# PSUM bank budget reworked: packed score buffers for both query tiles, one bank for the PV product, set-up sums moved to match

A Trainium2 kernel in raw Bass, reviewed for correctness before it was run.

## The reference

~~~python
import numpy as np
import jax
import jax.numpy as jnp
def _softmax(x, axis=-1):
    return jax.nn.softmax(x, axis=axis)
def _gelu(x):
    return jax.nn.gelu(x, approximate=True)
def _silu(x):
    return jax.nn.silu(x)
def _sigmoid(x):
    return jax.nn.sigmoid(x)
def _layernorm(x, axis=-1, eps=1e-05):
    m = jnp.mean(x, axis=axis, keepdims=True)
    v = jnp.var(x, axis=axis, keepdims=True)
    return (x - m) / jnp.sqrt(v + eps)
def _scatter_add(tgt, idx, src, axis=0):
    return tgt.at[idx].add(src)
def _segment_sum(src, seg, n):
    return jax.ops.segment_sum(src, seg, n)
kernel_name = 'mk_flamingo_gated_d1_seqx_r2_a74418'
def setup_inputs(seed: int=0):
    np.random.seed(seed)
    _w = jnp.asarray
    def _rec_inputs():
        import jax
        import jax.numpy as jnp
        _rk = jax.random.key(seed)
        x = 7.22e-05 + 1 * jax.random.normal(jax.random.fold_in(_rk, 1), (8, 224, 512), jnp.float32)
        _lenS = 224 - jax.random.randint(jax.random.fold_in(_rk, 7), (8,), 0, max(1, 224 // 4) + 1, jnp.int32)
        _lenS2 = 750 - jax.random.randint(jax.random.fold_in(_rk, 8), (8,), 0, max(1, 750 // 4) + 1, jnp.int32)
        _ctx_1024P = jax.random.normal(jax.random.fold_in(_rk, 11), (8, 16, 512), jnp.float32)
        _ctx_1024c = jax.random.dirichlet(jax.random.fold_in(_rk, 511), 0.3 * jnp.ones((16,), jnp.float32), (8, 750))
        _ctx_1024t = jnp.einsum('bsk,bkd->bsd', _ctx_1024c, _ctx_1024P)
        _ctx_1024t = _ctx_1024t * jax.lax.rsqrt(jnp.mean(jnp.square(_ctx_1024t)) + 1e-12) * 0.953939
        ctx_1024 = 4.13588e-05 + 0.999923 * (_ctx_1024t + 0.3 * jax.random.normal(jax.random.fold_in(_rk, 611), (8, 750, 512), jnp.float32))
        _g = jax.random.normal(jax.random.fold_in(_rk, 9001), (2, 1), jnp.float32)
        _g = jnp.sign(_g) * jnp.maximum(jnp.abs(_g), 1.0) + (_g == 0) * 1.0
        g_xattn = _g[0]
        g_ffn = _g[1]
        return (x, ctx_1024, g_xattn, g_ffn)
    x, ctx_1024, g_xattn, g_ffn = _rec_inputs()
    def _L0_xattn_setup():
        import jax, jax.numpy as jnp
        import numpy as np
        DIM = 512
        NUM_HEADS = 16
        HEAD_DIM = DIM // NUM_HEADS
        SCALE = HEAD_DIM ** (-0.5)
        def layer_norm(x, gamma, beta, eps=1e-05):
            mu = jnp.mean(x, axis=-1, keepdims=True)
            var = jnp.var(x, axis=-1, keepdims=True)
            return (x - mu) * jax.lax.rsqrt(var + eps) * gamma + beta
        key = jax.random.key(seed)
        ks = jax.random.split(key, 12)
        B, Nq, Nk, D = (4, 1024, 1024, DIM)
        s = D ** (-0.5)
        return {'query': jax.random.normal(ks[0], (B, Nq, D), jnp.float32), 'context': jax.random.normal(ks[1], (B, Nk, D), jnp.float32), 'Wq': jax.random.normal(ks[2], (D, D), jnp.float32) * s, 'bq': jnp.zeros((D,), jnp.float32), 'Wk': jax.random.normal(ks[3], (D, D), jnp.float32) * s, 'bk': jnp.zeros((D,), jnp.float32), 'Wv': jax.random.normal(ks[4], (D, D), jnp.float32) * s, 'bv': jnp.zeros((D,), jnp.float32), 'Wo': jax.random.normal(ks[5], (D, D), jnp.float32) * s, 'bo': jnp.zeros((D,), jnp.float32), 'gq': jnp.ones((D,), jnp.float32), 'betq': jnp.zeros((D,), jnp.float32), 'gkv': jnp.ones((D,), jnp.float32), 'betkv': jnp.zeros((D,), jnp.float32)}
    _L0_xattn_all = _L0_xattn_setup()
    _L0_xattn_in = {k: v for k, v in _L0_xattn_all.items() if k in ('Wq', 'bq', 'Wk', 'bk', 'Wv', 'bv', 'Wo', 'bo', 'gq', 'betq', 'gkv', 'betkv')}
    del _L0_xattn_all
    def _L0_ffn_setup():
        import jax, jax.numpy as jnp
        import numpy as np
        EPS = 1e-05
        def _quantize(W):
            gamma = jnp.mean(jnp.abs(W))
            return jnp.clip(jnp.round(W / (gamma + EPS)), -1.0, 1.0)
        key = jax.random.key(seed)
        k_x, k_w1, k_b1, k_w2, k_b2 = jax.random.split(key, 5)
        n_embd = 512
        d_ff = 4 * n_embd
        B, S = (4, 2048)
        bound1 = 1.0 / np.sqrt(n_embd)
        bound2 = 1.0 / np.sqrt(d_ff)
        x = jax.random.normal(k_x, (B, S, n_embd), dtype=jnp.float32)
        W1 = jax.random.uniform(k_w1, (d_ff, n_embd), jnp.float32, -bound1, bound1)
        b1 = jax.random.uniform(k_b1, (d_ff,), jnp.float32, -bound1, bound1)
        W2 = jax.random.uniform(k_w2, (n_embd, d_ff), jnp.float32, -bound2, bound2)
        b2 = jax.random.uniform(k_b2, (n_embd,), jnp.float32, -bound2, bound2)
        return {'x': x, 'W1': W1, 'b1': b1, 'W2': W2, 'b2': b2}
    _L0_ffn_all = _L0_ffn_setup()
    _L0_ffn_in = {k: v for k, v in _L0_ffn_all.items() if k in ('W1', 'b1', 'W2', 'b2')}
    del _L0_ffn_all
    return {'x': x, 'ctx_1024': ctx_1024, 'g_xattn': g_xattn, 'g_ffn': g_ffn, 'L0_xattn_Wq': _L0_xattn_in['Wq'], 'L0_xattn_bq': _L0_xattn_in['bq'], 'L0_xattn_Wk': _L0_xattn_in['Wk'], 'L0_xattn_bk': _L0_xattn_in['bk'], 'L0_xattn_Wv': _L0_xattn_in['Wv'], 'L0_xattn_bv': _L0_xattn_in['bv'], 'L0_xattn_Wo': _L0_xattn_in['Wo'], 'L0_xattn_bo': _L0_xattn_in['bo'], 'L0_xattn_gq': _L0_xattn_in['gq'], 'L0_xattn_betq': _L0_xattn_in['betq'], 'L0_xattn_gkv': _L0_xattn_in['gkv'], 'L0_xattn_betkv': _L0_xattn_in['betkv'], 'L0_ffn_W1': _L0_ffn_in['W1'], 'L0_ffn_b1': _L0_ffn_in['b1'], 'L0_ffn_W2': _L0_ffn_in['W2'], 'L0_ffn_b2': _L0_ffn_in['b2']}
def reference(x, ctx_1024, g_xattn, g_ffn, L0_xattn_Wq, L0_xattn_bq, L0_xattn_Wk, L0_xattn_bk, L0_xattn_Wv, L0_xattn_bv, L0_xattn_Wo, L0_xattn_bo, L0_xattn_gq, L0_xattn_betq, L0_xattn_gkv, L0_xattn_betkv, L0_ffn_W1, L0_ffn_b1, L0_ffn_W2, L0_ffn_b2):
    import jax
    import jax.numpy as jnp
    def _L0_xattn_ref(query, context, Wq, bq, Wk, bk, Wv, bv, Wo, bo, gq, betq, gkv, betkv):
        import jax, jax.numpy as jnp
        import numpy as np
        DIM = 512
        NUM_HEADS = 16
        HEAD_DIM = DIM // NUM_HEADS
        SCALE = HEAD_DIM ** (-0.5)
        def layer_norm(x, gamma, beta, eps=1e-05):
            mu = jnp.mean(x, axis=-1, keepdims=True)
            var = jnp.var(x, axis=-1, keepdims=True)
            return (x - mu) * jax.lax.rsqrt(var + eps) * gamma + beta
        B, Nq, D = query.shape
        H, Hd = (NUM_HEADS, HEAD_DIM)
        q = layer_norm(query, gq, betq)
        c = layer_norm(context, gkv, betkv)
        Q = (q @ Wq + bq).reshape(B, Nq, H, Hd).transpose(0, 2, 1, 3)
        K = (c @ Wk + bk).reshape(B, -1, H, Hd).transpose(0, 2, 1, 3)
        V = (c @ Wv + bv).reshape(B, -1, H, Hd).transpose(0, 2, 1, 3)
        attn = jnp.einsum('bhqd,bhkd->bhqk', Q, K) * SCALE
        attn = jax.nn.softmax(attn, axis=-1)
        out = jnp.einsum('bhqk,bhkd->bhqd', attn, V)
        out = out.transpose(0, 2, 1, 3).reshape(B, Nq, D)
        return out @ Wo + bo
    def _L0_ffn_ref(x, W1, b1, W2, b2):
        import jax, jax.numpy as jnp
        import numpy as np
        EPS = 1e-05
        def _quantize(W):
            gamma = jnp.mean(jnp.abs(W))
            return jnp.clip(jnp.round(W / (gamma + EPS)), -1.0, 1.0)
        Wq1 = _quantize(W1)
        Wq2 = _quantize(W2)
        h = jax.nn.relu(jnp.einsum('bsd,fd->bsf', x, Wq1) + b1)
        out = jnp.einsum('bsf,df->bsd', h, Wq2) + b2
        return out
    x = x + jnp.tanh(g_xattn[0]) * _L0_xattn_ref(_layernorm(x, axis=-1), ctx_1024, L0_xattn_Wq, L0_xattn_bq, L0_xattn_Wk, L0_xattn_bk, L0_xattn_Wv, L0_xattn_bv, L0_xattn_Wo, L0_xattn_bo, L0_xattn_gq, L0_xattn_betq, L0_xattn_gkv, L0_xattn_betkv)
    x = x + jnp.tanh(g_ffn[0]) * _L0_ffn_ref(_layernorm(x, axis=-1), L0_ffn_W1, L0_ffn_b1, L0_ffn_W2, L0_ffn_b2)
    return x
_drawn_inputs = setup_inputs
def setup_inputs(seed=0):
    import zlib
    import numpy as np
    out = dict(_drawn_inputs(seed))
    spreads = {'L0_xattn_bq': (0.0, 0.722),
     'L0_xattn_bk': (0.0, 2.0),
     'L0_xattn_bv': (0.0, 0.1),
     'L0_xattn_bo': (0.0, 0.1),
     'L0_xattn_gq': (1.0, 0.6),
     'L0_xattn_betq': (0.0, 0.734),
     'L0_xattn_gkv': (1.0, 0.2),
     'L0_xattn_betkv': (0.0, 0.1)}
    factors = {'L0_ffn_b1': 47.852, 'L0_ffn_b2': 64.0}
    for name, (base, spread) in spreads.items():
        noise = np.random.default_rng([zlib.crc32(name.encode()), seed]).standard_normal(out[name].shape)
        drawn = base * np.exp(spread * noise) if base else spread * noise
        out[name] = jnp.asarray(drawn.astype(out[name].dtype))
    for name, factor in factors.items():
        out[name] = (out[name] * factor).astype(out[name].dtype)
    return out
~~~

## The kernel before

This version passed the check below.

Parts that the change does not touch are left out, as marked.

~~~python
from contextlib import ExitStack
import concourse.bass as bass
from concourse import mybir
ALU = mybir.AluOpType
ACT = mybir.ActivationFunctionType
AX = mybir.AxisListType
F32 = mybir.dt.float32
F16 = mybir.dt.float16
F8 = mybir.dt.float8e4
P = 128
B, NQ, NK, D = 8, 224, 750, 512
H, HD = 16, 32
F = 2048
DC = D // P
FC = F // P
KT, KR = 6, 125
K16 = KR // 16 * 16
KH = NK // 2
QSTART = (0, NQ - P)
QNEW = (0, 2 * P - NQ)
EPS = 1e-5
SPLIT_ROWS = 3 * HD
MAX_END = SPLIT_ROWS + 2
STACK_ROWS = MAX_END + 1
VW = HD + 1
Z_SCALE, W_SCALE, Y_SCALE = 16.0, 64.0, 4.0
QK_SCALE, V_SCALE, M_SCALE = 4.0, 16.0, 16.0
PSUM_TO_QK = QK_SCALE / (Z_SCALE * W_SCALE)
PSUM_TO_V = V_SCALE / (Z_SCALE * W_SCALE)
PSUM_TO_O = 1.0 / (V_SCALE * W_SCALE)
EXP_SCALE = HD ** -0.5 / (QK_SCALE * QK_SCALE)
SHIFT = 47.0
PIECES = 16
PIECE_RING = 3
NORM = ("stat", "rstd", "norm", "cx", "xx")
PREP = ("q", "k", "v")
FINISH = ("divide", "ot", "bias", "op", "rstd2", "norm2", "yt", "bias2", "f1", "f2")
FILL_KINDS = ("cx", "xx", "q", "k", "v", "mr", "ot", "op", "yt", "f1", "f2")
SLOT_WORK = [
# ... lines 40 to 56 left out
OPEN, FIRST, SECOND, INNER = (0, 0, 0, 1), (0, 1, 0, 1), (1, 1, 0, 1), (1, 1, 1, 1)
THIRD_LAST, SECOND_LAST, LAST = (1, 1, 1, 0), (1, 0, 1, 0), (0, 0, 1, 0)
ORDER = [OPEN, FIRST, SECOND] + [INNER] * (B - 3) + [THIRD_LAST, SECOND_LAST, LAST]
SET_UP = ("gain", "weight", "bias_sum", "bias_ready", "load_pieces", "piece_sum", "tot", "bo_sum",
          "threshold", "ternary", "reload")
OPEN_WORK = [
# ... lines 63 to 70 left out
FIRST_WORK = [
# ... lines 72 to 89 left out
SECOND_WORK = [
# ... lines 91 to 110 left out
SECOND_LAST_WORK = [
# ... lines 112 to 128 left out
LAST_WORK = [
# ... lines 130 to 133 left out
WORK = {OPEN: OPEN_WORK + [[]] * (H - 1), FIRST: FIRST_WORK, SECOND: SECOND_WORK,
# ... lines 135 to 154 left out
def gated_block(nc, x, ctx_in, w_q, w_k, w_v, w_o, w1t, w2t, cols, bo, b2, g_x, g_f, out):
    with ExitStack() as ctx:
        def sb(name, shape, dt):
            return ctx.enter_context(nc.sbuf_tensor(name, shape, dt))
        def sem(name):
            return ctx.enter_context(nc.semaphore(name))
# ... lines 161 to 163 left out
        ctx_raw = sb("ctx_raw", [P, KT, D], F32)
        kh = sb("k_stage_hi", [P, DC, NK], F16)
        kl = sb("k_stage_lo", [P, DC, NK], F16)
        qk_full = sb("qk_full", [P, 2, 2 * NQ], F32)
        ctx_t = [sb(f"ctx_t_{part}", [P, DC, NK], F16) for part in ("hi", "lo")]
        x_t = [sb(f"x_t_{part}", [P, DC, NQ], F16) for part in ("hi", "lo")]
        qh = sb("q_stage_hi", [P, DC, NQ], F16)
        ql = sb("q_stage_lo", [P, DC, NQ], F16)
        v_stage = sb("v_stage", [P, KT, H, 2, VW], F16)
        v_flat = sb("v_now", [P, KT * H * 2 * VW], F16)
        v_now = v_flat[:, :].rearrange("p (i h s d) -> p i h s d", i=KT, h=H, s=2)
        k_flat = sb("k_stack", [P, H * NK], F16)
        k_stack = k_flat[:, :].rearrange("p (h n) -> p h n", h=H)
        q_stack = sb("q_stack", [P, H, NQ], F16)
        p_full = sb("p_full", [P, 2, 2 * NQ], F32)
# ... lines 179 to 187 left out
        xb = sb("x_residual", [P, 2, D], F32)
        o_sum = sb("o_sum", [P, 2, H, VW], F32)
        yo = sb("rows_to_turn", [P, 2, D], F32)
        bo_row = sb("bo_row", [P, D], F32)
        b2_row = sb("b2_row", [P, D], F32)
        ident = sb("ident", [P, P], F32)
        ident16 = sb("ident16", [P, P], F16)
        ones = sb("ones", [P, P], F32)
        col = sb("columns", [P, 44], F32)
        g2 = sb("gates", [P, 2], F32)
# ... lines 198 to 206 left out
        mv2 = sb("mean_var2", [P, 2, 2], F32)
        r2 = sb("rstd2", [P, 5, 2], F32)
        minus_m = sb("minus_m", [48, H * NK // 48], F16)
        minus_half = sb("minus_half", [P, 8], F32)
        mx = sb("row_max", [P, H, 2], F32)
        mhl = sb("row_max_parts", [P, H, 2, 2], F16)
        rden = sb("rden", [P, 2, H], F32)
        abs_sum = sb("abs_sum", [P, PIECES], F32)
        abs_tot = sb("abs_tot", [P, 2], F32)
        thr = sb("thresholds", [P, 4], F32)
        raw = {"k": k_flat[:, 0:2 * DC * D], "v": k_flat[:, 2 * DC * D:4 * DC * D],
               "q": v_flat[:, 0:2 * DC * D], "o": p_flat[:, 0:2 * DC * D]}
        raw = {n: a.bitcast(F32).rearrange("p (c n) -> p c n", c=DC) for n, a in raw.items()}
        piece = h_flat[:, 0:PIECE_RING * 2048].bitcast(F32).rearrange("p (r n) -> p r n", r=PIECE_RING)
        above, below = (yo[:, j, :].bitcast(F16) for j in range(2))
        bias_rows = q_stack[0:1, :, :].rearrange("p h n -> p (h n)")[:, 0:2 * 12 * P].bitcast(F32)
        bv_wide = o_sum[:, :, :, :].rearrange("p a b c -> p (a b c)")[:, 0:DC * P]
        bv_wide = bv_wide.rearrange("p (c n) -> p c n", c=DC)
        ps_score = ctx.enter_context(nc.psum_tensor("ps_score", [P, 2, 512], F32))
        ps_exp = ctx.enter_context(nc.psum_tensor("ps_exp", [P, 2, 512], F32))
        ps_pv = ctx.enter_context(nc.psum_tensor("ps_pv", [P, 2, 512], F32))
        ps_fill = ctx.enter_context(nc.psum_tensor("ps_fill", [P, 2, 512], F32))
        ps_bias = [ps_pv[0:1, 0, :], ps_pv[0:1, 1, :], ps_score[0:1, 0, :]]
        ctx_loaded, x_loaded, xb_loaded = sem("ctx_loaded"), sem("x_loaded"), sem("xb_loaded")
        kq_landed = [sem(f"kq_landed{c}") for c in range(DC)]
        v_landed = [sem(f"v_landed{c}") for c in range(DC)]
        out_stored = sem("out_stored")
        w_loaded = {n: sem(f"w{n}_loaded") for n in "qkvo"}
        small_loaded = sem("small_loaded")
        piece_loaded = [sem(f"piece_loaded{r}") for r in range(PIECE_RING)]
        piece_summed, piece_done = sem("piece_summed"), sem("piece_done")
        piece_compared = sem("piece_compared")
        consts, rows_set = sem("consts"), sem("rows_set")
        gate_ready, gains_ready = sem("gate_ready"), sem("gains_ready")
        bias_row_ready, bias_turned = sem("bias_row_ready"), sem("bias_turned")
        w_hi, w_split = sem("w_hi"), sem("w_split")
        bias_sums, bias_step, wide_ready = sem("bias_sums"), sem("bias_step"), sem("wide_ready")
        bo_sums, bo_step = sem("bo_sums"), sem("bo_step")
        tot_ready, tot_all, thr_step = sem("tot_ready"), sem("tot_all"), sem("thr_step")
        fill_ready = sem("fill_ready")
        scores_ready, max_taken = sem("scores_ready"), sem("max_taken")
        max_hi, max_split = sem("max_hi"), sem("max_split")
        shift_rows = sem("shift_rows")
        logits_ready, exp_done, p_split = sem("logits_ready"), sem("exp_done"), sem("p_split")
        pv_done, o_taken = sem("pv_done"), sem("o_taken")
        o_recip, o_normed = sem("o_recip"), sem("o_normed")
        stats1_step, stats1, rstd1_step = sem("stats1_step"), sem("stats1"), sem("rstd1_step")
# ... lines 254 to 266 left out
        FREED = {"cx": (ctx_split, 6, 0), "xx": (x_split, 2, 0), "q": (qk_lifted, 10, 0),
# ... lines 268 to 273 left out
        def freed(kind, i, b):
            s, per_batch, first = FREED[kind]
            return s, batch_of(kind, i, b) * per_batch + (first + max(i, 0) + 1)
        block = ctx.enter_context(nc.Block())
        def iterations(body):
            for b in range(B + 1):
# ... lines 280 to 283 left out
        def _(sp):
# ... lines 285 to 291 left out
            def copy_kq(g):
                for part, (ks, qs) in enumerate(((kh, qh), (kh, ql), (kl, qh))):
                    for stack, stage in ((q_stack, qs), (k_stack, ks)):
                        sp.dma_start(stack[HD * part:HD * part + HD, 4 * g:4 * g + 4, :],
                                     stage[HD * g:HD * g + HD, :, :]).then_inc(kq_landed[g], 16)
# ... lines 297 to 299 left out
            def body(b, stages):
                attend, prep, finish, norm = stages
                n = b + 1
                if finish:
                    sp.wait_ge(out_stored, b * 32)
                    load_x(b - 1, xb, xb_loaded)
                if norm and stages != OPEN:
                    sp.wait_ge(ctx_split, n * 6 + 6)
                    load_ctx(n + 1)
# ... lines 309 to 334 left out
            for a, b_ in ((col[:, :], cols), (g2[:, 0:1], g_x.partition_broadcast(P)),
                          (g2[:, 1:2], g_f.partition_broadcast(P)),
                          (bo_row[:, :], bo.partition_broadcast(P)), (b2_row[:, :], b2.partition_broadcast(P))):
                sp.dma_start(a, b_).then_inc(small_loaded, 16)
            for name, w in (("q", w_q), ("k", w_k), ("v", w_v), ("o", w_o)):
                sp.dma_start(raw[name], w.rearrange("(c p) n -> p c n", p=P)).then_inc(w_loaded[name], 16)
            sp.wait_ge(bias_row_ready, 3)
            sp.dma_start(bias[:, :], bias_rows).then_inc(bias_turned, 16)
            sp.wait_ge(w_split, 3 * DC)
            sp.wait_ge(consts, 8)
            for row in range(SPLIT_ROWS, STACK_ROWS):
                sp.dma_start(k_flat[row:row + 1, :], minus_m[:, :]).then_inc(rows_set, 16)
            body(-1, FIRST)
# ... lines 348 to 355 left out
                src = w2t[(k16 - 8) * 2 * P:(k16 - 7) * 2 * P, :].rearrange("(c p) n -> p c n", p=P)
                dst = piece[:, k % PIECE_RING, :].rearrange("p (c n) -> p c n", c=2)
            eng.dma_start(dst, src).then_inc(piece_loaded[k % PIECE_RING], 16)
        @block.tensor
        def _(pe):
            def three(out_ap, left, right, order=((0, 0), (0, 1), (1, 0)), chunks=DC, ready=None):
                n = 0
                for c in range(chunks):
                    if ready:
                        ready(c)
                    for a, b_ in order:
                        last = pe.matmul(out_ap, left(a, c), right(b_, c), start=(n == 0),
                                         stop=(n == chunks * len(order) - 1))
                        n += 1
                return last
            def score(n, h, t):
                if t == 0 and h % 4 == 0:
                    pe.wait_ge(kq_landed[h // 4], n * 96 + 96)
                if not (n == 0 and h + t == 0):
                    pe.wait_ge(max_taken, n * 32 + (2 * h + t))
                for half in range(2):
                    last = pe.matmul(ps_score[:, half, 0:KH],
                                     q_stack[0:SPLIT_ROWS, h, QSTART[t]:QSTART[t] + P],
                                     k_stack[0:SPLIT_ROWS, h, half * KH:half * KH + KH],
                                     start=True, stop=True)
                last.then_inc(scores_ready, 1)
            def expo(b, h, u):
                if u == 0 and h % 2 == 0:
                    pe.wait_ge(shift_rows, b * 8 + (h // 2 + 1))
                if not (b * 48 + 3 * h + u < 2):
                    pe.wait_ge(exp_done, b * 48 + (3 * h + u - 1))
                for kt in (2 * u, 2 * u + 1):
                    last = pe.matmul(ps_exp[0:KR, (3 * h + u) % 2, (kt % 2) * NQ:(kt % 2) * NQ + NQ],
                                     k_stack[0:STACK_ROWS, h, kt * KR:kt * KR + KR],
                                     q_stack[0:STACK_ROWS, h, :], start=True, stop=True)
                last.then_inc(logits_ready, 1)
            def pv(b, h):
                if h % 4 == 0:
                    pe.wait_ge(v_landed[h // 4], b * 16 + 16)
                pe.wait_ge(p_split, b * 48 + (3 * h + 3))
                if not (b * 16 + h < 2):
                    pe.wait_ge(o_taken, b * 16 + (h - 1))
                for t in range(2):
                    for kt in range(KT):
                        for part in (ph, pl):
                            q0 = (kt % 2) * NQ + QSTART[t]
                            last = pe.matmul(
                                ps_pv[:, h % 2, t * 2 * VW:(t + 1) * 2 * VW],
                                part[0:KR, 3 * (h % 2) + kt // 2, q0:q0 + P],
                                v_now[0:KR, kt, h].rearrange("p a b -> p (a b)"),
                                start=(kt == 0 and part is ph), stop=(kt == KT - 1 and part is pl))
                last.then_inc(pv_done, 1)
            def turn(rows, bank, src, size=P):
                for c in range(DC):
                    last = pe.transpose(ps_fill[:, bank, c * size:(c + 1) * size],
                                        src[0:rows, c * P:(c + 1) * P], ident[0:rows, 0:rows])
                return last
            def fill(kind, i, b, bank):
                n, p_ = b + 1, b - 1
                if kind == "cx":
                    pe.wait_ge(ctx_normed, (b + 2) * 6 + (i + 1))
                    last = turn(KR, bank, ctx_raw[:, i, :], KR)
                elif kind == "xx":
                    pe.wait_ge(x_normed, (b + 2) * 2 + (i + 1))
                    last = turn(P, bank, xq[:, i, :])
                elif kind == "q":
# ... lines 422 to 429 left out
                elif kind == "k":
                    if i == 0:
                        pe.wait_ge(ctx_split, n * 6 + 6)
                        if b == -1:
                            pe.wait_ge(w_split, 2 * DC)
                    m, r = slice((i // 2) * P, (i // 2 + 1) * P), slice((i % 2) * KH, (i % 2 + 1) * KH)
                    last = three(ps_fill[:, bank, 0:KH], lambda a, c: whl["k"][a][:, c, m],
                                 lambda a, c: ctx_t[a][:, c, r])
                elif kind == "v":
                    if i == 0 and b == -1:
                        pe.wait_ge(w_split, 3 * DC)
                    r = slice(i * KR, (i + 1) * KR)
                    last = three(ps_fill[0:KR, bank, :], lambda a, c: ctx_t[a][:, c, r],
                                 lambda a, c: whl["v"][a][:, c, :])
                elif kind == "mr":
                    m, nb = (i, b) if i > 0 else (0, n)
                    pe.wait_ge(max_split, nb * 8 + (m + 1))
                    for h in (2 * m, 2 * m + 1):
                        for t in range(2):
                            frm, to = q_cols(t)
                            last = pe.matmul(
                                ps_fill[SPLIT_ROWS:MAX_END, bank, (h % 2) * NQ + to.start:(h % 2) * NQ + to.stop],
                                mhl[:, h, t, :], ident16[:, frm], start=True, stop=True,
                                tile_position=(0, SPLIT_ROWS))
                elif kind == "ot":
                    pe.wait_ge(o_normed, p_ * 2 + (i + 1))
# ... lines 456 to 477 left out
                    t, w = i // 2, slice((i % 2) * 256, (i % 2 + 1) * 256)
                    r = slice(QSTART[t], QSTART[t] + P)
                    last = three(ps_fill[:, bank, 0:256], lambda a, c: (hh, hl)[a][:, c, r],
                                 lambda a, c: w2q[:, c, w], order=((0, 0), (1, 0)), chunks=FC,
                                 ready=ready if i == 0 else None)
                last.then_inc(fill_ready, 1)
            def bias_sum(j):
                name, beta = (("q", 16), ("k", 24), ("v", 24))[j]
                if j == 0:
                    pe.wait_ge(small_loaded, 80)
                pe.wait_ge(w_loaded[name], 16)
                for c in range(DC):
                    last = pe.matmul(ps_bias[j], col[:, beta + c:beta + c + 1], raw[name][:, c, :],
                                     start=(c == 0), stop=(c == DC - 1))
                last.then_inc(bias_sums, 1)
            def bo_sum():
                pe.wait_ge(wide_ready, DC)
                for c in range(DC):
                    last = pe.matmul(ps_pv[:, 1, :], bv_wide[:, c, :], raw["o"][:, c, :],
                                     start=(c == 0), stop=(c == DC - 1))
                last.then_inc(bo_sums, 1)
            def threshold():
                pe.wait_ge(tot_ready, 2)
                pe.matmul(ps_pv[:, 0, 0:2], ones[:, :], abs_tot[:, :], start=True, stop=True).then_inc(tot_all, 1)
            def before(stages):
                return ORDER[ORDER.index(stages) - 1]
            def body(b, stages):
                done = []
                if stages != OPEN:
                    last_two = fill_list(before(stages))[-2:] + (fill_list(INNER)[-2:] if stages == INNER else [])
                    for s, value in {freed(*f, b - 1)[0].name: freed(*f, b - 1) for f in last_two}.values():
                        pe.wait_ge(s, value)
                for slot in range(H):
                    for kind, i in slot_steps(slot, *stages):
                        if kind == "score":
                            h = (slot + 4) % H
                            score(b + 1 if slot >= 12 else b, h, i)
                        elif kind == "expo":
                            expo(b, slot, i)
                        elif kind == "pv":
                            pv(b if slot else b - 1, i)
                        elif kind == "bias_sum":
# ... lines 520 to 535 left out
            pe.wait_ge(thr_step, 1)
            pe.wait_ge(bo_step, 2)
            pe.wait_ge(rows_set, 16 * (STACK_ROWS - SPLIT_ROWS))
            iterations(body)
        @block.scalar
        def _(act):
            def expo(b, h, u):
                k = 3 * h + u
                act.wait_ge(logits_ready, b * 48 + (k + 1))
                if not (b * 48 + k < 2):
                    act.wait_ge(p_split, b * 48 + (k - 1))
                if u == 0 and not (b * 16 + h < 2):
                    act.wait_ge(pv_done, b * 16 + (h - 1))
                unit = 3 * (h % 2) + u
# ... lines 550 to 553 left out
            def fill(kind, i, b, bank, ready):
# ... lines 555 to 568 left out
                elif kind == "q":
                    if b == -1 and i == 0:
                        act.wait_ge(bias_step, 3)
                    if not (b == -1):
# ... lines 573 to 619 left out
            def weight_hi(k):
# ... lines 621 to 626 left out
                at += 0 if name == "o" else c
                nc.scalar.activation(whl[name][0][:, c, :], raw[name][:, c, :], ACT.Copy,
                                     scale=gains[:, at:at + 1]).then_inc(w_hi, 1)
            def sum_piece(k):
# ... lines 631 to 653 left out
                            load_piece(act, PIECES + i + PIECE_RING)
                        elif kind == "norm2":
                            norm2(b - 1, i)
                        elif kind in FILL_KINDS:
                            fill(kind, i, b, done % 2, fills_before(b) + (done + 1))
                            done += 1
            act.wait_ge(consts, 8)
            act.wait_ge(small_loaded, 80)
            nc.scalar.activation(gt[:, :], g2[:, :], ACT.Tanh).then_inc(gate_ready, 1)
            body(-2, OPEN)
            body(-1, FIRST)
            act.wait_ge(w_split, 4 * DC)
            act.wait_ge(bo_sums, 1)
            iterations(body)
        @block.vector
        def _(dve):
            def score(n, h, t):
                dve.wait_ge(scores_ready, n * 32 + (2 * h + t + 1))
                nc.vector.tensor_reduce(mx[:, h, t:t + 1], ps_score[:, :, 0:KH], AX.XY, ALU.max) \
                    .then_inc(max_taken, 1)
            def split_max(n, m):
                dve.wait_ge(max_taken, n * 32 + (4 * m + 4))
                nc.vector.tensor_scalar(mhl[:, 2 * m:2 * m + 2, :, 0], mx[:, 2 * m:2 * m + 2, :], 1.0 / M_SCALE,
                                        None, ALU.mult).then_inc(max_hi, 1)
                dve.wait_ge(max_hi, n * 8 + (m + 1))
                nc.vector.scalar_tensor_tensor(mhl[:, 2 * m:2 * m + 2, :, 1], mx[:, 2 * m:2 * m + 2, :],
                                               1.0 / M_SCALE, mhl[:, 2 * m:2 * m + 2, :, 0],
                                               ALU.mult, ALU.subtract).then_inc(max_split, 1)
            def expo(b, h, u):
                k, unit = 3 * h + u, 3 * (h % 2) + u
                dve.wait_ge(exp_done, b * 48 + (k + 1))
                nc.vector.tensor_tensor(pl[0:KR, unit, :], p_full[0:KR, k % 2, :], ph[0:KR, unit, :],
                                        ALU.subtract).then_inc(p_split, 1)
            def take_o(b, h):
                dve.wait_ge(pv_done, b * 16 + (h + 1))
                if h == 0 and not (b == 0):
                    dve.wait_ge(o_normed, b * 2)
                nc.vector.tensor_reduce(o_sum[:, :, h, :],
                                        ps_pv[:, h % 2, 0:4 * VW].rearrange("p (t s d) -> p t d s", t=2, s=2),
                                        AX.X, ALU.add).then_inc(o_taken, 1)
            def divide(b):
                dve.wait_ge(o_taken, b * 16 + 16)
                nc.vector.reciprocal(rden[:, :, :], o_sum[:, :, :, HD]).then_inc(o_recip, 1)
                dve.wait_ge(o_recip, b + 1)
                for t in range(2):
                    nc.vector.tensor_tensor(yo[:, t, :].rearrange("p (h d) -> p h d", h=H),
                                            o_sum[:, t, :, 0:HD],
                                            rden[:, t, :].unsqueeze(2).to_broadcast([P, H, HD]),
                                            ALU.mult).then_inc(o_normed, 1)
            def stat(n, j):
                if j == 0:
                    dve.wait_ge(ctx_loaded, n * 32 + 32)
                if j == KT:
                    dve.wait_ge(x_loaded, n * 32 + 32)
                if j < KT:
                    nc.vector.bn_stats(bn1[0:KR, j, :], ctx_raw[0:KR, j, :]).then_inc(stats1_step, 1)
                else:
                    nc.vector.bn_stats(bn1[:, j, :], xq[:, j - KT, :]).then_inc(stats1_step, 1)
                if j == KT + 1:
                    if not (n == 0):
                        dve.wait_ge(x_normed, n * 2)
                    dve.wait_ge(stats1_step, n * 8 + 8)
# ... lines 716 to 729 left out
            def fill(kind, i, b, bank, ready):
                n, p_ = b + 1, b - 1
                if kind == "cx":
                    dve.wait_ge(ctx_hi, (b + 2) * 6 + (i + 1))
                    r = slice(i * KR, (i + 1) * KR)
                    nc.vector.scalar_tensor_tensor(
                        ctx_t[1][:, :, r], ps_fill[:, bank, 0:DC * KR].rearrange("p (c n) -> p c n", c=DC),
                        Z_SCALE, ctx_t[0][:, :, r], ALU.mult, ALU.subtract).then_inc(ctx_split, 1)
                elif kind in ("xx", "ot", "yt"):
                    dst, scale, hi, s = {"xx": (x_t, Z_SCALE, x_hi, x_split), "ot": (o_t, 1.0, o_hi, o_split),
# ... lines 740 to 743 left out
                    nc.vector.scalar_tensor_tensor(dst[1][:, :, to], src, scale, dst[0][:, :, to],
                                                   ALU.mult, ALU.subtract).then_inc(s, 1)
                elif kind == "q":
                    if i == 0 and not (b == -1):
                        for g in range(4):
                            dve.wait_ge(kq_landed[g], n * 96)
# ... lines 750 to 753 left out
                elif kind == "k":
                    dve.wait_ge(qk_lifted, n * 10 + (i + 3))
                    nc.vector.tensor_copy(kh[:, i // 2, (i % 2) * KH:(i % 2 + 1) * KH],
                                          qk_full[:, i % 2, 0:KH]).then_inc(qk_hi, 1)
                elif kind == "v":
                    dve.wait_ge(v_hi, n * 6 + (i + 1))
                    nc.vector.scalar_tensor_tensor(
                        v_stage[0:KR, i, :, 1, 0:HD], ps_fill[0:KR, bank, :].rearrange("p (h d) -> p h d", h=H),
                        PSUM_TO_V, v_stage[0:KR, i, :, 0, 0:HD], ALU.mult, ALU.subtract).then_inc(v_split, 1)
                elif kind == "op":
                    dve.wait_ge(fill_ready, ready)
                    dve.wait_ge(xb_biased, p_ * 2 + (i + 1))
                    nc.vector.scalar_tensor_tensor(xb[:, i, :], ps_fill[:, bank, :], PSUM_TO_O, xb[:, i, :],
                                                   ALU.mult, ALU.add).then_inc(x1_ready, 1)
                    if i == 1:
                        stats_finish(p_)
# ... lines 770 to 774 left out
                elif kind == "f2":
# ... lines 776 to 778 left out
                    nc.vector.scalar_tensor_tensor(xb[:, i // 2, w], ps_fill[:, bank, 0:256], gains[:, 9:10],
                                                   xb[:, i // 2, w], ALU.mult, ALU.add).then_inc(out_ready, 1)
            def gain():
                dve.wait_ge(small_loaded, 80)
                nc.vector.tensor_scalar(gains[:, 0:4], col[:, 12:16], W_SCALE, None, ALU.mult).then_inc(gains_ready, 1)
                nc.vector.tensor_scalar(gains[:, 4:8], col[:, 20:24], W_SCALE, None, ALU.mult).then_inc(gains_ready, 1)
                dve.wait_ge(gate_ready, 1)
                nc.vector.tensor_scalar(gains[:, 8:9], gt[:, 0:1], W_SCALE, None, ALU.mult).then_inc(gains_ready, 1)
                nc.vector.tensor_scalar(gains[:, 9:10], gt[:, 1:2], 1.0 / Y_SCALE, None, ALU.mult) \
                    .then_inc(gains_ready, 1)
                nc.vector.tensor_scalar(b1y[:, :], col[:, 28:44], Y_SCALE, None, ALU.mult)
                nc.vector.tensor_scalar(b2_row[:, :], b2_row[:, :], gt[:, 1:2], None, ALU.mult).then_inc(bo_step, 1)
                dve.wait_ge(gains_ready, 4)
            def weight_lo(k):
# ... lines 793 to 795 left out
                dve.wait_ge(w_hi, k + 1)
                nc.vector.scalar_tensor_tensor(whl[name][1][:, c, :], raw[name][:, c, :], gains[:, at:at + 1],
                                               whl[name][0][:, c, :], ALU.mult, ALU.subtract).then_inc(w_split, 1)
            def bias_row(j):
                dve.wait_ge(bias_sums, j + 1)
                nc.vector.tensor_copy(bias_rows.rearrange("o (p j c) -> o j c p", p=P, j=3)[:, j],
                                      ps_bias[j].rearrange("o (c p) -> o c p", c=DC)).then_inc(bias_row_ready, 1)
            def bias_ready():
                dve.wait_ge(bias_turned, 16)
                nc.vector.tensor_tensor(bias[:, :], bias[:, :], col[:, 0:12], ALU.add).then_inc(bias_step, 1)
                dve.wait_ge(bias_step, 1)
                nc.vector.tensor_scalar(bias4[:, :], bias[:, 0:8], QK_SCALE, None, ALU.mult).then_inc(bias_step, 2)
                for c in range(DC):
                    nc.vector.tensor_scalar(bv_wide[:, c, :], ones[:, :], bias[:, 8 + c:9 + c], None,
                                            ALU.mult).then_inc(wide_ready, 1)
            def tot():
                dve.wait_ge(piece_summed, PIECES)
                for j in range(2):
                    nc.vector.tensor_reduce(abs_tot[:, j:j + 1], abs_sum[:, 8 * j:8 * j + 8], AX.X, ALU.add) \
                        .then_inc(tot_ready, 1)
            def bo_ready():
                dve.wait_ge(bo_sums, 1)
                nc.vector.tensor_tensor(bo_row[:, :], ps_pv[:, 1, :], bo_row[:, :], ALU.add).then_inc(bo_step, 1)
                dve.wait_ge(bo_step, 2)
                nc.vector.tensor_scalar(bo_row[:, :], bo_row[:, :], gt[:, 0:1], None, ALU.mult).then_inc(bo_step, 1)
            def threshold():
                dve.wait_ge(tot_all, 1)
                nc.vector.tensor_scalar(thr[:, 0:2], ps_pv[:, 0, 0:2], 0.5 / (D * F), 0.5 * EPS, ALU.mult, ALU.add) \
                    .then_inc(thr_step, 1)
                dve.wait_ge(thr_step, 1)
                nc.vector.tensor_scalar(thr[:, 2:4], thr[:, 0:2], -1.0, None, ALU.mult).then_inc(thr_step, 1)
            def compare(k):
                j, kk = k // 8, PIECES + k
                dve.wait_ge(piece_loaded[kk % PIECE_RING], 16 * (kk // PIECE_RING + 1))
                if k == 0:
                    dve.wait_ge(thr_step, 2)
                else:
                    dve.wait_ge(piece_done, k)
                nc.vector.tensor_scalar(above, piece[:, kk % PIECE_RING, :], thr[:, j:j + 1], None, ALU.is_gt)
                nc.vector.tensor_scalar(below, piece[:, kk % PIECE_RING, :], thr[:, 2 + j:3 + j], None, ALU.is_lt) \
                    .then_inc(piece_compared, 1)
            def body(b, stages):
                done = 0
                attend, prep, finish, norm = stages
                for slot in range(H):
                    m = slot // 2 + 1
                    if slot % 2 == 0 and (prep if m == H // 2 else attend):
                        split_max(b if m < H // 2 else b + 1, m % (H // 2))
                    for kind, i in slot_steps(slot, *stages):
# ... lines 845 to 882 left out
            dve.wait_ge(consts, 5)
            nc.vector.memset(thr[:, :], 0.0).then_inc(out_ready, 4)
            body(-2, OPEN)
            body(-1, FIRST)
# ... lines 887 to 889 left out
        def _(pool):
            def rstd(r, step, base, width, mean, done):
                nc.gpsimd.tensor_tensor(r[:, 1, :], r[:, 0, :], minus_half[:, 0:width], ALU.pow).then_inc(step, 1)
                pool.wait_ge(step, base + 1)
                nc.gpsimd.tensor_tensor(r[:, 2, :], r[:, 1, :], r[:, 1, :], ALU.mult).then_inc(step, 1)
                pool.wait_ge(step, base + 2)
                nc.gpsimd.tensor_tensor(r[:, 2, :], r[:, 2, :], r[:, 0, :], ALU.mult).then_inc(step, 1)
                pool.wait_ge(step, base + 3)
                nc.gpsimd.tensor_scalar(r[:, 2, :], r[:, 2, :], -0.5, 1.5, ALU.mult, ALU.add).then_inc(step, 1)
                pool.wait_ge(step, base + 4)
                nc.gpsimd.tensor_tensor(r[:, 3, :], r[:, 1, :], r[:, 2, :], ALU.mult).then_inc(step, 1)
                pool.wait_ge(step, base + 5)
                nc.gpsimd.tensor_tensor(r[:, 4, :], mean, r[:, 3, :], ALU.mult).then_inc(step, 1)
                pool.wait_ge(step, base + 6)
                nc.gpsimd.tensor_scalar(r[:, 4, :], r[:, 4, :], -1.0, None, ALU.mult).then_inc(done, 1)
            def rstd_prep(n):
                pool.wait_ge(stats1, n + 1)
                nc.gpsimd.tensor_scalar(r1[:, 0, 0:KT], mv1[:, 0:KT, 1], EPS, None, ALU.add).then_inc(rstd1_step, 1)
                nc.gpsimd.tensor_scalar(r1[:, 0, KT:8], mv1[:, KT:8, 1], 1.0 + EPS, EPS * EPS, ALU.mult, ALU.add) \
                    .then_inc(rstd1_step, 1)
                pool.wait_ge(rstd1_step, n * 8 + 2)
                rstd(r1, rstd1_step, n * 8 + 2, 8, mv1[:, :, 0], norm1_ready)
            def rstd_finish(p_):
                pool.wait_ge(stats2, p_ + 1)
                nc.gpsimd.tensor_scalar(r2[:, 0, :], mv2[:, :, 1], EPS, None, ALU.add).then_inc(rstd2_step, 1)
                pool.wait_ge(rstd2_step, p_ * 7 + 1)
                rstd(r2, rstd2_step, p_ * 7 + 1, 2, mv2[:, :, 0], norm2_ready)
            def bias_x1(p_):
                pool.wait_ge(y_normed, p_ * 2 + 2)
                for t in range(2):
                    nc.gpsimd.tensor_tensor(xb[:, t, :], xb[:, t, :], b2_row[:, :], ALU.add).then_inc(x1_biased, 1)
            def bias_residual(p_):
                pool.wait_ge(xb_loaded, p_ * 32 + 32)
                for t in range(2):
                    nc.gpsimd.tensor_tensor(xb[:, t, :], xb[:, t, :], bo_row[:, :], ALU.add).then_inc(xb_biased, 1)
            def fill(kind, i, b):
                n, p_ = b + 1, b - 1
# ... lines 927 to 966 left out
            nc.gpsimd.tensor_copy(ident16[:, :], ident[:, :]).then_inc(consts, 1)
            nc.gpsimd.memset(ones[:, :], 1.0).then_inc(consts, 1)
            nc.gpsimd.memset(minus_half[:, :], -0.5)
            nc.gpsimd.memset(mv1[:, :, :], 1.0)
            nc.gpsimd.memset(v_stage[:, :, :, :, HD:VW], 0.0).then_inc(consts, 1)
            pool.wait_ge(consts, 5)
            nc.gpsimd.memset(v_stage[:, :, :, 0, HD:VW], 1.0).then_inc(consts, 1)
            nc.gpsimd.memset(minus_m[:, :], -M_SCALE).then_inc(consts, 1)
            pool.wait_ge(consts, 7)
            nc.gpsimd.memset(q_stack[SPLIT_ROWS:STACK_ROWS, :, :], -SHIFT).then_inc(consts, 1)
            pool.wait_ge(consts, 8)
            body(-2, OPEN)
            body(-1, FIRST)
            pool.wait_ge(bo_step, 3)
            iterations(body)
def kernel(**inputs):
# ... lines 983 to 1002 left out
    args = {k: nc.dram_tensor(k, v.shape, _mybir.dt.from_np(v.dtype), kind="ExternalInput").ap()
            for k, v in arrays.items()}
    out = nc.dram_tensor("out", a["x"].shape, _mybir.dt.float32, kind="ExternalOutput").ap()
# ... lines 1006 to 1009 left out
~~~

## The change

The change lets TensorE compute the scores of one query tile while VectorE still takes the row maximum of the other. The 750 keys of both tiles are packed side by side into three PSUM banks, with `SCORE_KEYS` cutting each matmul at a bank edge, and the wait on `max_taken` is loosened by one. The third bank comes from `ps_pv`, which now has a single buffer guarded by a stricter `o_taken` wait. The set-up sums for bias, `bo` and the thresholds move to the new places, with one extra wait where two of them now share a bank.

~~~diff
--- before.py
+++ after.py
@@ -15,8 +15,9 @@
 FC = F // P
 KT, KR = 6, 125
 K16 = KR // 16 * 16
 KH = NK // 2
+SCORE_KEYS = (((0, 512), (512, NK)), ((0, 1024 - NK), (1024 - NK, NK)))
 QSTART = (0, NQ - P)
 QNEW = (0, 2 * P - NQ)
 EPS = 1e-5
 SPLIT_ROWS = 3 * HD
@@ -221,13 +222,13 @@
         above, below = (yo[:, j, :].bitcast(F16) for j in range(2))
         bias_rows = q_stack[0:1, :, :].rearrange("p h n -> p (h n)")[:, 0:2 * 12 * P].bitcast(F32)
         bv_wide = o_sum[:, :, :, :].rearrange("p a b c -> p (a b c)")[:, 0:DC * P]
         bv_wide = bv_wide.rearrange("p (c n) -> p c n", c=DC)
-        ps_score = ctx.enter_context(nc.psum_tensor("ps_score", [P, 2, 512], F32))
+        ps_score = ctx.enter_context(nc.psum_tensor("ps_score", [P, 3 * 512], F32))
         ps_exp = ctx.enter_context(nc.psum_tensor("ps_exp", [P, 2, 512], F32))
-        ps_pv = ctx.enter_context(nc.psum_tensor("ps_pv", [P, 2, 512], F32))
+        ps_pv = ctx.enter_context(nc.psum_tensor("ps_pv", [P, 512], F32))
         ps_fill = ctx.enter_context(nc.psum_tensor("ps_fill", [P, 2, 512], F32))
-        ps_bias = [ps_pv[0:1, 0, :], ps_pv[0:1, 1, :], ps_score[0:1, 0, :]]
+        ps_bias = [ps_score[0:1, j * 512:(j + 1) * 512] for j in range(3)]
         ctx_loaded, x_loaded, xb_loaded = sem("ctx_loaded"), sem("x_loaded"), sem("xb_loaded")
         kq_landed = [sem(f"kq_landed{c}") for c in range(DC)]
         v_landed = [sem(f"v_landed{c}") for c in range(DC)]
         out_stored = sem("out_stored")
@@ -370,14 +371,14 @@
                 return last
             def score(n, h, t):
                 if t == 0 and h % 4 == 0:
                     pe.wait_ge(kq_landed[h // 4], n * 96 + 96)
-                if not (n == 0 and h + t == 0):
-                    pe.wait_ge(max_taken, n * 32 + (2 * h + t))
-                for half in range(2):
-                    last = pe.matmul(ps_score[:, half, 0:KH],
+                if not (n == 0 and h == 0):
+                    pe.wait_ge(max_taken, n * 32 + (2 * h + t - 1))
+                for k0, k1 in SCORE_KEYS[t]:
+                    last = pe.matmul(ps_score[:, t * NK + k0:t * NK + k1],
                                      q_stack[0:SPLIT_ROWS, h, QSTART[t]:QSTART[t] + P],
-                                     k_stack[0:SPLIT_ROWS, h, half * KH:half * KH + KH],
+                                     k_stack[0:SPLIT_ROWS, h, k0:k1],
                                      start=True, stop=True)
                 last.then_inc(scores_ready, 1)
             def expo(b, h, u):
                 if u == 0 and h % 2 == 0:
@@ -392,16 +393,16 @@
             def pv(b, h):
                 if h % 4 == 0:
                     pe.wait_ge(v_landed[h // 4], b * 16 + 16)
                 pe.wait_ge(p_split, b * 48 + (3 * h + 3))
-                if not (b * 16 + h < 2):
-                    pe.wait_ge(o_taken, b * 16 + (h - 1))
+                if not (b * 16 + h < 1):
+                    pe.wait_ge(o_taken, b * 16 + h)
                 for t in range(2):
                     for kt in range(KT):
                         for part in (ph, pl):
                             q0 = (kt % 2) * NQ + QSTART[t]
                             last = pe.matmul(
-                                ps_pv[:, h % 2, t * 2 * VW:(t + 1) * 2 * VW],
+                                ps_pv[:, t * 2 * VW:(t + 1) * 2 * VW],
                                 part[0:KR, 3 * (h % 2) + kt // 2, q0:q0 + P],
                                 v_now[0:KR, kt, h].rearrange("p a b -> p (a b)"),
                                 start=(kt == 0 and part is ph), stop=(kt == KT - 1 and part is pl))
                 last.then_inc(pv_done, 1)
@@ -492,14 +493,15 @@
                 last.then_inc(bias_sums, 1)
             def bo_sum():
                 pe.wait_ge(wide_ready, DC)
                 for c in range(DC):
-                    last = pe.matmul(ps_pv[:, 1, :], bv_wide[:, c, :], raw["o"][:, c, :],
+                    last = pe.matmul(ps_pv[:, :], bv_wide[:, c, :], raw["o"][:, c, :],
                                      start=(c == 0), stop=(c == DC - 1))
                 last.then_inc(bo_sums, 1)
             def threshold():
                 pe.wait_ge(tot_ready, 2)
-                pe.matmul(ps_pv[:, 0, 0:2], ones[:, :], abs_tot[:, :], start=True, stop=True).then_inc(tot_all, 1)
+                pe.wait_ge(bo_step, 2)
+                pe.matmul(ps_pv[:, 0:2], ones[:, :], abs_tot[:, :], start=True, stop=True).then_inc(tot_all, 1)
             def before(stages):
                 return ORDER[ORDER.index(stages) - 1]
             def body(b, stages):
                 done = []
@@ -668,9 +670,9 @@
         @block.vector
         def _(dve):
             def score(n, h, t):
                 dve.wait_ge(scores_ready, n * 32 + (2 * h + t + 1))
-                nc.vector.tensor_reduce(mx[:, h, t:t + 1], ps_score[:, :, 0:KH], AX.XY, ALU.max) \
+                nc.vector.tensor_reduce(mx[:, h, t:t + 1], ps_score[:, t * NK:(t + 1) * NK], AX.X, ALU.max) \
                     .then_inc(max_taken, 1)
             def split_max(n, m):
                 dve.wait_ge(max_taken, n * 32 + (4 * m + 4))
                 nc.vector.tensor_scalar(mhl[:, 2 * m:2 * m + 2, :, 0], mx[:, 2 * m:2 * m + 2, :], 1.0 / M_SCALE,
@@ -688,9 +690,9 @@
                 dve.wait_ge(pv_done, b * 16 + (h + 1))
                 if h == 0 and not (b == 0):
                     dve.wait_ge(o_normed, b * 2)
                 nc.vector.tensor_reduce(o_sum[:, :, h, :],
-                                        ps_pv[:, h % 2, 0:4 * VW].rearrange("p (t s d) -> p t d s", t=2, s=2),
+                                        ps_pv[:, 0:4 * VW].rearrange("p (t s d) -> p t d s", t=2, s=2),
                                         AX.X, ALU.add).then_inc(o_taken, 1)
             def divide(b):
                 dve.wait_ge(o_taken, b * 16 + 16)
                 nc.vector.reciprocal(rden[:, :, :], o_sum[:, :, :, HD]).then_inc(o_recip, 1)
@@ -814,14 +816,14 @@
                     nc.vector.tensor_reduce(abs_tot[:, j:j + 1], abs_sum[:, 8 * j:8 * j + 8], AX.X, ALU.add) \
                         .then_inc(tot_ready, 1)
             def bo_ready():
                 dve.wait_ge(bo_sums, 1)
-                nc.vector.tensor_tensor(bo_row[:, :], ps_pv[:, 1, :], bo_row[:, :], ALU.add).then_inc(bo_step, 1)
+                nc.vector.tensor_tensor(bo_row[:, :], ps_pv[:, :], bo_row[:, :], ALU.add).then_inc(bo_step, 1)
                 dve.wait_ge(bo_step, 2)
                 nc.vector.tensor_scalar(bo_row[:, :], bo_row[:, :], gt[:, 0:1], None, ALU.mult).then_inc(bo_step, 1)
             def threshold():
                 dve.wait_ge(tot_all, 1)
-                nc.vector.tensor_scalar(thr[:, 0:2], ps_pv[:, 0, 0:2], 0.5 / (D * F), 0.5 * EPS, ALU.mult, ALU.add) \
+                nc.vector.tensor_scalar(thr[:, 0:2], ps_pv[:, 0:2], 0.5 / (D * F), 0.5 * EPS, ALU.mult, ALU.add) \
                     .then_inc(thr_step, 1)
                 dve.wait_ge(thr_step, 1)
                 nc.vector.tensor_scalar(thr[:, 2:4], thr[:, 0:2], -1.0, None, ALU.mult).then_inc(thr_step, 1)
             def compare(k):
~~~

## The check

The check is the build for the chip, then a run in the instruction-level simulator with its race detector on. The run must end, and the outputs must be finite and agree with the reference within bounds. The ways it can end:

A. it passes
B. a data race: two accesses to the same memory (SBUF, PSUM or DRAM) that nothing orders, a PSUM bank conflict among them
C. a semaphore race: a wait that different increments can meet, or an increment or clear that is not ordered with a wait and can change what the wait sees
D. deadlock or hang: instructions wait on each other for ever, whether the build finds the cycle, the simulator stops, or the run times out
E. NaN or inf turns up in an output or on the way
F. wrong values: finite, but they differ from the reference by more than the check allows
G. a read of memory that was never written or still holds another tile's data, or an access out of bounds
H. the build refuses the kernel: no space, an operand or instruction that the hardware rules do not allow, or a check of the builder such as low-precision accumulation
I. the chip stops the program with an error

## The review, before the run

**Space and shapes.** The banks are 3 (`ps_score`) + 2 (`ps_exp`) + 1 (`ps_pv`) + 2 (`ps_fill`) = 8, which fits exactly. Tile 0 writes columns 0–512 and 512–750. Tile 1 writes 750+0 to 750+274 = 1024, then 1024–1500. No matmul crosses a bank and none exceeds 512 columns. The reduction reads `t * NK:(t + 1) * NK`, and every column of it is written, so there is no NaN. The maximum covers the same 750 keys as before.

**Score banks: the place that deserves the least trust.** The byte ranges of the two tiles are disjoint, but the banks are not. Tile 0 occupies banks 0 and 1, and tile 1 occupies banks 1 and 2. Bank 1 holds tile 0 in columns 512–750 and tile 1 in columns 750–1024, on all 128 partitions.

The new wait is `pe.wait_ge(max_taken, n * 32 + (2 * h + t - 1))`. Score number s therefore starts once reductions 0 to s−2 are done, and reduction s−1 may still be running.
- `score(0, 0, 1)` has no `max_taken` wait at all. Its first matmul writes columns 750–1024 in bank 1. Meanwhile VectorE, released by `scores_ready` ≥ 1, reads columns 0–750 in banks 0 and 1.
- `score(0, 1, 0)` waits for `max_taken` ≥ 1, which covers only the reduction of (0, 0). Its second matmul writes 512–750 in bank 1 while the reduction of (0, 1) may be reading 750–1500, which starts in bank 1.
- The pattern repeats for every head and batch.

The old wait, `2 * h + t`, ordered each write behind all earlier reductions. The other visible waits in `score` concern `kq_landed`. A wait in another step could order a few of these pairs by accident, but the loosened wait exists to permit this overlap. The Trainium skill's PSUM page says a TensorE write and a VectorE read in one bank and quadrant collide even at disjoint columns, so the guard must go by bank. Clearing written-bits with `start=True` is harmless here, since nothing accumulates across these matmuls and the data stays.

**PV bank.** `pe.wait_ge(o_taken, b * 16 + h)` orders each `pv` after the read of every earlier head, including h = 0 of the next batch. The two groups in the bank run one after the other. `take_o(h-1)` needs `pv(h-1)`, and for head 0 of a later batch also `o_normed`. No cycle appears if VectorE follows the shared step list, though its dispatch lines are not shown.

**Set-up.** `ps_bias` uses one score bank per j. VectorE reads all three before `bias_step` reaches 3. The q fill waits for that value, and `kq_landed` follows it, so `score(0, 0, 0)` is ordered. `bo_sum` and `threshold` now share the `ps_pv` bank. The added `pe.wait_ge(bo_step, 2)` needs both the `b2_row` product and the read of `ps_pv` by `bo_ready`, because the third increment itself waits for 2. This should not block if the work lists run `bo_sum` before `threshold`. The waits on `thr_step` and `bo_step` before `iterations(body)` protect the first `pv`.

**Semaphore counts.** `scores_ready` and `max_taken` still rise once per score, 32 per batch. `o_taken` rises 16 per batch. No new incrementer appears.

**Numerics.** The operands and the maximum are unchanged. `pv` accumulates in the same order.

The remaining doubts are whether the detector judges by bank or by bytes, and the unseen order of the work lists.

Chances: A 18%, B 70%, C 1%, D 6%, E 1%, F 1%, G 1%, H 1%, I 1%.

Forecast: B

## The result

The version failed with a data race.

~~~text
PsumBankConflict: PSUM bank conflict (core 0): DVE READ(ps_score) and the earlier PE WRITE(ps_score) both use PSUM bank 1, partitions 0-31, and nothing orders them: the earlier instruction is PE instruction #239 and engine DVE is only synchronized with PE instructions through #226. Two engines may not access one 2048-byte PSUM bank within the same 32-partition quadrant at the same time, reads included and whether or not their bytes overlap (here partitions 0-127 on PE and 0-127 on DVE): the bank is one single-ported RAM per partition and the hardware does not arbitrate. On trn2 the NEFF runs to completion and NRT reports TRAINIUM_NC_ERROR_TYPE_PSUM_COLLISION (NRT_EXEC_COMPLETED_WITH_ERR, code 1004), a colliding read can return corrupted data and a colliding Activation or DVE write is mostly dropped; measured for every pairing of a PE write, an Activation read or write and a DVE read or write in one block, clean across quadrants and across banks. Order the two with a semaphore wait, or put them on different banks. (neuron-cc's scheduler fences such pairs, in a pass concourse does not run; Tile serializes the accesses to each PSUM bank.)
Prior Instruction I-738 :  PE Matmult out=[dt.float32@ps_score_set+750:[[1536, 128], [1, 274]]] in=[dt.float16@k_stack_set:[[12000, 96], [1, 274]], dt.float16@q_stack_set+96:[[3584, 96], [1, 128]]] start_tensor_calc=True stop_tensor_calc=True tile_size=(128, 128) tile_position=(0, 0) 
Current Instruction I-14069 : DVE TensorReduce wait:S[scores_ready]>=1 out=[dt.float32@row_max_set:[[32, 128], [1, 1]]] in=[dt.float32@ps_score_set:[[1536, 128], [1, 750]]] op=AluOpType.max axis=AxisListType.X  update:S[max_taken]++1
~~~

## The repair

A later version passed the same check. Against the failing version:

~~~diff
--- before.py
+++ after.py
@@ -10,19 +10,21 @@
 P = 128
 B, NQ, NK, D = 8, 224, 750, 512
 H, HD = 16, 32
 F = 2048
 DC = D // P
 FC = F // P
 KT, KR = 6, 125
 K16 = KR // 16 * 16
 KH = NK // 2
-SCORE_KEYS = (((0, 512), (512, NK)), ((0, 1024 - NK), (1024 - NK, NK)))
+SCORE_AT = (0, 3 * 512 - NK)
+OWN_KEYS = ((0, 512), (NK - 512, NK))
+SHARED_KEYS = ((512, NK), (0, NK - 512))
 QSTART = (0, NQ - P)
 QNEW = (0, 2 * P - NQ)
 EPS = 1e-5
 SPLIT_ROWS = 3 * HD
 MAX_END = SPLIT_ROWS + 2
 STACK_ROWS = MAX_END + 1
 VW = HD + 1
 Z_SCALE, W_SCALE, Y_SCALE = 16.0, 64.0, 4.0
 QK_SCALE, V_SCALE, M_SCALE = 4.0, 16.0, 16.0
@@ -363,29 +365,33 @@
                 n = 0
                 for c in range(chunks):
                     if ready:
                         ready(c)
                     for a, b_ in order:
                         last = pe.matmul(out_ap, left(a, c), right(b_, c), start=(n == 0),
                                          stop=(n == chunks * len(order) - 1))
                         n += 1
                 return last
+            def score_part(h, t, keys):
+                return pe.matmul(ps_score[:, SCORE_AT[t] + keys[0]:SCORE_AT[t] + keys[1]],
+                                 q_stack[0:SPLIT_ROWS, h, QSTART[t]:QSTART[t] + P],
+                                 k_stack[0:SPLIT_ROWS, h, keys[0]:keys[1]], start=True, stop=True)
             def score(n, h, t):
+                if not (n == 0 and h + t == 0):
+                    pe.wait_ge(max_taken, n * 32 + (2 * h + t))
                 if t == 0 and h % 4 == 0:
                     pe.wait_ge(kq_landed[h // 4], n * 96 + 96)
-                if not (n == 0 and h == 0):
-                    pe.wait_ge(max_taken, n * 32 + (2 * h + t - 1))
-                for k0, k1 in SCORE_KEYS[t]:
-                    last = pe.matmul(ps_score[:, t * NK + k0:t * NK + k1],
-                                     q_stack[0:SPLIT_ROWS, h, QSTART[t]:QSTART[t] + P],
-                                     k_stack[0:SPLIT_ROWS, h, k0:k1],
-                                     start=True, stop=True)
-                last.then_inc(scores_ready, 1)
+                    score_part(h, t, OWN_KEYS[t])
+                score_part(h, t, SHARED_KEYS[t]).then_inc(scores_ready, 1)
+                if t == 0:
+                    score_part(h, 1, OWN_KEYS[1])
+                elif h % 4 < 3:
+                    score_part(h + 1, 0, OWN_KEYS[0])
             def expo(b, h, u):
                 if u == 0 and h % 2 == 0:
                     pe.wait_ge(shift_rows, b * 8 + (h // 2 + 1))
                 if not (b * 48 + 3 * h + u < 2):
                     pe.wait_ge(exp_done, b * 48 + (3 * h + u - 1))
                 for kt in (2 * u, 2 * u + 1):
                     last = pe.matmul(ps_exp[0:KR, (3 * h + u) % 2, (kt % 2) * NQ:(kt % 2) * NQ + NQ],
                                      k_stack[0:STACK_ROWS, h, kt * KR:kt * KR + KR],
                                      q_stack[0:STACK_ROWS, h, :], start=True, stop=True)
@@ -665,19 +671,19 @@
             body(-2, OPEN)
             body(-1, FIRST)
             act.wait_ge(w_split, 4 * DC)
             act.wait_ge(bo_sums, 1)
             iterations(body)
         @block.vector
         def _(dve):
             def score(n, h, t):
                 dve.wait_ge(scores_ready, n * 32 + (2 * h + t + 1))
-                nc.vector.tensor_reduce(mx[:, h, t:t + 1], ps_score[:, t * NK:(t + 1) * NK], AX.X, ALU.max) \
+                nc.vector.tensor_reduce(mx[:, h, t:t + 1], ps_score[:, SCORE_AT[t]:SCORE_AT[t] + NK], AX.X, ALU.max) \
                     .then_inc(max_taken, 1)
             def split_max(n, m):
                 dve.wait_ge(max_taken, n * 32 + (4 * m + 4))
                 nc.vector.tensor_scalar(mhl[:, 2 * m:2 * m + 2, :, 0], mx[:, 2 * m:2 * m + 2, :], 1.0 / M_SCALE,
                                         None, ALU.mult).then_inc(max_hi, 1)
                 dve.wait_ge(max_hi, n * 8 + (m + 1))
                 nc.vector.scalar_tensor_tensor(mhl[:, 2 * m:2 * m + 2, :, 1], mx[:, 2 * m:2 * m + 2, :],
                                                1.0 / M_SCALE, mhl[:, 2 * m:2 * m + 2, :, 0],
                                                ALU.mult, ALU.subtract).then_inc(max_split, 1)
~~~

## Which parts matter

Each of these was run through the same check:

- the repair without its part at lines 674 to 674 (from `nc.vector.tensor_reduce(mx[:, h, t:t + 1], ps_score[:, t * NK:(t + 1) `) of the failing version: read memory that it had not written, or went out of bounds ("RuntimeError: Attempt to read data for psum tensor ps_score (id: 1) accessed memory that's partially uninitialized")

## Why

**The fault.** Two lines cause it together. `last = pe.matmul(ps_score[:, t * NK + k0:t * NK + k1],` packs tile 0 into columns 0–750 and tile 1 into columns 750–1500 of `ps_score`. `pe.wait_ge(max_taken, n * 32 + (2 * h + t - 1))` lets TensorE run one score ahead of the row maxima. A bank holds 512 fp32 columns, so bank 1 is columns 512–1024. It holds the last 238 columns of tile 0 and the first 274 of tile 1.

**How the message arises.** The matmul named writes `ps_score_set+750` with 274 columns, reads `k_stack_set` at offset 0 and reads `q_stack_set+96`. Since `QSTART[1]` is 224 − 128 = 96, this is the first matmul of `score(0, 0, 1)`. For n = 0 and h = 0 the failing version skips the `max_taken` wait.

The reduction waits for `S[scores_ready]>=1` and reads 750 columns from column 0, so it is the reduction of (0, 0, 0). That semaphore value orders it only behind the PE instructions through the matmuls of `score(0, 0, 0)`. Nothing orders it against the later matmul. Both touch bank 1 on all 128 partitions.

The code implies the mirror case as well. `score(0, 1, 0)` waits for one reduction and writes columns 512–750 while the reduction of (0, 0, 1) may read from column 750. The run stopped before reaching it. The other matmul of each tile lands in a bank that the running reduction does not read: bank 2 during tile 0's reduction, bank 0 during tile 1's.

**What removes it.** The repair splits each tile by bank.
- `SCORE_AT = (0, 3 * 512 - NK)` puts tile 1 at 786–1536.
- `OWN_KEYS` then falls wholly in bank 0 for tile 0 and in bank 2 (1024–1536) for tile 1.
- `SHARED_KEYS` falls in bank 1, at 512–750 and 786–1024.
- `pe.wait_ge(max_taken, n * 32 + (2 * h + t))` puts each shared part behind every earlier reduction.
- After the increment of `scores_ready`, only the next tile's own part is issued early. During the reduction of (h, 0) it goes to bank 2, whose last reader was finished by `max_taken` ≥ 2h. During the reduction of (h, 1) it goes to bank 0, whose last reader was finished by 2h + 1.

This cures the fault. The accesses that share a bank are now ordered, and the overlap that remains is between different banks. At each group of four heads the own part of tile 0 is not issued ahead, because `kq_landed` for the new group must come first.

**The part that was run.** Without the new range in the reduction, the version stops with "accessed memory that's partially uninitialized". Tile 1 is then read from 750, while its writes begin at 786, so columns 750–785 were never written on partitions 1–127 (the `ps_bias` sums wrote partition 0 alone). That line is needed to match the new layout. The run says nothing about ordering.

**Not involved.** The single-bank `ps_pv`, the `o_taken` wait, the new `ps_bias` places and the added `pe.wait_ge(bo_step, 2)` are unchanged in the version that passed. Moving the `kq_landed` wait below the `max_taken` wait has no evident bearing on the conflict; it was not run alone.

**Smaller repair, not run.** Restoring the old condition and the value `2 * h + t` in the failing layout should also end the conflict, at the cost of the overlap. The evidence does not settle the timing of either form.

## On a chip

It can do harm when the matmul writes bank 1 while the reduction reads bank 1, which the wait permits. The Trainium skill's page "PSUM — Partial Sum Buffer" reports that a TensorE write against a VectorE read in one bank and quadrant raises an error even at disjoint columns, ending the run with status 1004, and that colliding reads mostly return wrong data. Here the row maximum would be the value at risk.

## The review in hindsight

The review was right, and it named the very pair in the message: the first matmul of `score(0, 0, 1)` against the reduction released by `scores_ready` ≥ 1.

The step that decided it was turning columns into banks: "Bank 1 holds tile 0 in columns 512–750 and tile 1 in columns 750–1024". It then asked which reductions the loosened wait still covers. The space check alone, three whole banks with no matmul across an edge, would have looked clean.

It left open "whether the detector judges by bank or by bytes". The message answers that: the conflict stands "whether or not their bytes overlap". It was also right to pass the PV bank and the set-up sums, which the passing version keeps unchanged. No real flaw stands out.

## What to carry to other kernels

When a wait on a PSUM buffer is loosened to allow overlap, convert every read and write range into 2 KiB banks and 32-partition quadrants, and check that accesses of different engines now allowed at the same time share no bank within a quadrant. Disjoint columns are not enough. If two buffers must share a bank, split the work so that only the parts in private banks run ahead, each still behind the last read of its own bank, and the shared part keeps the strict wait. When the layout moves, move the reader's range with it, since one left behind can read columns that nobody wrote or that hold other data.
